# A change to a kernel

A Trainium2 kernel in raw Bass. Each change is traced through the code before it is run; then its result is given, and at the end why.

## The inputs

The reference program's inputs, by name, type and shape:

~~~text
x: float32 [6250, 256]
src: int32 [106250]
dst: int32 [106250]
edge_attr_16: float32 [106250, 16]
edge_attr_4: float32 [106250, 4]
edge_attr_64: float32 [106250, 64]
L0_gnn_W_up0: float32 [64, 64]
L0_gnn_W_up1: float32 [64, 64]
L0_gnn_M1: float32 [16, 64]
L0_gnn_M2: float32 [64, 64]
L0_gnn_M3: float32 [64, 64]
L0_gnn_M4: float32 [64, 256]
L0_gnn_W_lin0: float32 [64, 64]
L0_gnn_W_lin1: float32 [64, 64]
L0_gnn_Wsc0: float32 [64, 64]
L0_gnn_Wsc1: float32 [64, 64]
L0_gnn_Wc0: float32 [64, 5]
L0_gnn_Wc1: float32 [64, 4]
L0_gnn_WB0: float32 [64, 64]
L0_gnn_WB1: float32 [64, 64]
L0_gnn_gamma0: float32 [64]
L0_gnn_beta0: float32 [64]
L0_gnn_gamma1: float32 [64]
L1_gnn_W_src: float32 [256, 256]
L1_gnn_gamma: float32 [256]
L1_gnn_beta: float32 [256]
L2_gnn_W: float32 [256, 256]
L2_gnn_W_e: float32 [64, 256]
L2_gnn_att_src: float32 [8, 32]
L2_gnn_att_dst: float32 [8, 32]
L2_gnn_att_edge: float32 [8, 32]
L2_gnn_bias: float32 [256]
L2_gnn_gamma: float32 [256]
L2_gnn_beta: float32 [256]
L3_gnn_W: float32 [256, 256]
L3_gnn_att_src: float32 [8, 32]
L3_gnn_att_dst: float32 [8, 32]
L3_gnn_bias: float32 [256]
L3_gnn_gamma: float32 [256]
L3_gnn_beta: float32 [256]
~~~

## The kernel

This version passes the check below. Parts that the changes do not touch are left out, as marked.

~~~python
from contextlib import ExitStack
import numpy as np
import concourse.bass as bass
from concourse import mybir
F32 = mybir.dt.float32
BF16 = mybir.dt.bfloat16
I32 = mybir.dt.int32
ALU = mybir.AluOpType
ACT = mybir.ActivationFunctionType
AX = mybir.AxisListType
DVE = mybir.EngineType.DVE
PE = mybir.EngineType.PE
ds = bass.ds
P = 128
N, E, D = 6250, 106250, 256
# ... lines 16 to 21 left out
ST = ET + NT
# ... lines 23 to 25 left out
H, CH = 8, 32
HW = CH + 1
TW = H * HW
# ... lines 29 to 34 left out
U = 16
NB = ST // U
# ... lines 37 to 43 left out
HQ = H // 4
# ... lines 45 to 90 left out
def skewed(eng, times, ahead, behind):
    ahead(0, 0, 0)
    for t in range(1, 4):
        ahead(t, t % 2, t // 2)
        behind(t - 1, (t - 1) % 2, (t - 1) // 2)
    with eng.Fori(2, times // 2) as i:
        ahead(i * 2, 0, i)
        behind(i * 2 - 1, 1, i - 1)
        ahead(i * 2 + 1, 1, i)
        behind(i * 2, 0, i)
    behind(times - 1, 1, times // 2 - 1)
# ... lines 102 to 107 left out
def later(i):
    return not isinstance(i, int) or i > 0
def known(eng, value):
    return value if isinstance(value, int) else eng.lower_val(value)
def reach(eng, sem, value):
    if not isinstance(value, int) or value > 0:
        eng.wait_ge(sem, value)
# ... lines 115 to 120 left out
class Projection:
    names = ["w", "fold", "st", "ag", "ep", "sq", "rc", "h", "tr", "ht", "mm", "o", "st0", "st1", "kp", "sum", "sc"]
    def __init__(self, nc, k, tag, s, es, outputs, width, split=False, att=None, self_score=False):
        self.nc, self.k, self.outputs, self.split, self.att, self.self_score = nc, k, outputs, split, att, self_score
        self.S = {n: s[tag + n] for n in self.names}
        def sb(name, shape):
            return es.enter_context(nc.sbuf_tensor(tag + name, shape, F32))
# ... lines 128 to 142 left out
        self.psT = es.enter_context(nc.psum_tensor(tag + "psT", [P, 2, 512], F32))
# ... lines 144 to 152 left out
        nc, S, b = self.nc, self.S, t % 2
# ... lines 154 to 165 left out
    def norm(self, v, t):
        nc, S, k, at = self.nc, self.S, self.k, slice(t * G, (t + 1) * G)
# ... lines 168 to 173 left out
        nc, S, k = self.nc, self.S, self.k
# ... lines 175 to 185 left out
    def turn(self, pe, n):
        pe.wait_ge(self.S["h"], n + 1)
        reach(pe, self.S["ht"], n - 1)
        for q in range(2):
            ins = self.nc.tensor.transpose(self.psT[:, n % 2, q * P:(q + 1) * P], self.h[:, n % 2, q * P:(q + 1) * P],
                                           self.k.ident[:, :])
        ins.then_inc(self.S["tr"], 1)
    def copy(self, eng, n, scalar=False):
        eng.wait_ge(self.S["tr"], n + 1)
        reach(eng, self.S["mm"], n - 1)
        to, of = self.hT[:, n % 2, :, :].rearrange("p q c -> p (q c)"), self.psT[:, n % 2, 0:2 * P]
# ... lines 197 to 213 left out
        nc, S, t = self.nc, self.S, n // G
# ... lines 215 to 236 left out
        nc, S, w = self.nc, self.S, self.w
# ... lines 238 to 254 left out
    def scores(self, v):
# ... lines 256 to 270 left out
def prepare(nc, k, load_weights):
# ... lines 272 to 276 left out
    with es:
        S = {n: s["prep_" + n] for n in names + soft}
        def sb(name, shape, dt=F32):
            return es.enter_context(nc.sbuf_tensor("prep_" + name, shape, dt))
# ... lines 281 to 308 left out
        use = sb("use", [P, Z])
# ... lines 310 to 320 left out
        by = sb("by", [NB, 5, U])
        lastp = sb("lastp", [NB, 1])
        big2 = sb("big2", [NB, NT])
        ct = sb("ct", [NB, 1])
        heads = sb("heads", [NB, HD])
        usew = sb("usew", [NB, P])
# ... lines 327 to 335 left out
        def _(sp):
# ... lines 337 to 369 left out
            sp.dma_start(lastp[1:NB, :], k.meta[2, 0:ST].rearrange("(b u) -> b u", u=U)[0:NB - 1, U - 1:U],
# ... lines 371 to 383 left out
        def _(g):
# ... lines 385 to 396 left out
            c.inc(g.memset(k.ident[:, :], 0.0))
# ... lines 398 to 401 left out
            c.inc(g.affine_select(out=k.ident[:, :], in_=k.ident[:, :], compare_op=ALU.not_equal, fill=1.0,
# ... lines 403 to 450 left out
        def _(pe):
            def turned():
                pe.wait_ge(S["gs"], 1)
                for m in range(Z):
                    nc.tensor.transpose(ps[m // 4][:, m % 4 * P:(m % 4 + 1) * P], srcf[:, m, :], k.ident[:, :])
                pe.wait_ge(S["sc"], 1)
                for m in range(Z):
                    nc.tensor.transpose(ps[2 + m // 4][:, m % 4 * P:(m % 4 + 1) * P], rel[:, m, :], k.ident[:, :])
                pe.wait_ge(S["mt"], 1)
                nc.tensor.transpose(ps[1][0:4 * Z, 3 * P:4 * P], meta[:, :, :].rearrange("p a m -> p (a m)"),
                                    k.ident[:, :]).then_inc(S["tr"], 1)
            def turned2():
                pe.wait_ge(S["mt"], 2)
                nc.tensor.transpose(ps[0][0:2 * Z, 0:P], meta2[:, :, :].rearrange("p a m -> p (a m)"), k.ident[:, :]
                                    ).then_inc(S["tr"], 1)
            def turned3():
                pe.wait_ge(S["ct"], 2)
                nc.tensor.transpose(ps[2][0:1, 0:NB], ct[:, :], k.ident[0:NB, 0:NB])
                nc.tensor.transpose(ps[2][:, 64:64 + NB], usew[:, :], k.ident[0:NB, 0:NB]).then_inc(S["tr"], 1)
# ... lines 470 to 473 left out
            turned()
            pe.wait_ge(pj.S["w"], 16 * 8)
            for n in range(NT + 1):
                if n < NT:
                    pj.turn(pe, n)
# ... lines 479 to 485 left out
        def _(v):
# ... lines 487 to 597 left out
            for a in range(2):
                rows_ = heads[:, a * HQ * K:(a + 1) * HQ * K].rearrange("b (h u) -> b h u", u=K)
                nc.vector.tensor_copy(rows_[:, :, 1 - a:K - a], each(by[:, 3 + a, :], 1, [NB, HQ, U])).then_inc(S["cv"], 1)
            step(nc.vector.tensor_tensor(big2[:, 1:NT], lastp[:, :].broadcast_to([NB, NT - 1]), thr[0:NB, 1:NT], ALU.is_ge))
# ... lines 602 to 604 left out
            nc.vector.tensor_scalar(heads[:, 2 * HQ * K:2 * HQ * K + P], k.iota[0:NB, :], lastp[:, 0:1], None,
                                    ALU.is_equal).then_inc(S["cv"], 1)
            nc.vector.tensor_scalar(heads[:, HD - 1:HD], by[:, 0, 0:1], -1.0, None, ALU.is_ge).then_inc(S["cv"], 1)
            step(nc.vector.tensor_copy(usew[:, :].rearrange("b (h u) -> b h u", u=U), each(by[:, 2, :], 1, [NB, H, U])))
# ... lines 609 to 612 left out
            c.inc(nc.vector.memset(nt[:, NB - 1:NB, U], 0))
            c.inc(nc.vector.tensor_copy(nt[:, 0:NB - 1, U], ps[2][0:1, 1:NB]))
            step(nc.vector.tensor_copy(k.mask[:, :], ps[2][:, 64:64 + NB]))
            project(THIRD, NT)
def project(nc, k, tag, load_weights, weight_loads, outputs, width, att=None, self_score=False):
    es, s = scope(nc, [tag + n for n in Projection.names])
    with es:
        pj = Projection(nc, k, tag, s, es, outputs, width, att=att, self_score=self_score)
        S = pj.S
# ... lines 622 to 639 left out
        def _(pe):
# ... lines 641 to 643 left out
            for n in range(NT + 1):
                if n < NT:
                    pj.turn(pe, n)
# ... lines 647 to 649 left out
        def _(v):
# ... lines 651 to 664 left out
            if att:
                pj.keep(v, NG - 1)
                pj.scores(v)
def aggregate(nc, k, tag, w_e, att_edge):
# ... lines 669 to 671 left out
    with es:
        S = {n: s[tag + n] for n in names + ["gat0", "gat1", "gat2", "gat3"]}
        def sb(name, shape, dt=F32):
            return es.enter_context(nc.sbuf_tensor(tag + name, shape, dt))
        def pt(name, shape):
            return es.enter_context(nc.psum_tensor(tag + name, shape, F32))
# ... lines 678 to 710 left out
        def _(sp):
# ... lines 712 to 714 left out
            def load(t, c, i, left):
# ... lines 716 to 721 left out
                if left and not (isinstance(t, int) and t == NF - 1):
# ... lines 723 to 743 left out
        def _(pe):
            def turn(t, b, n):
                pe.wait_ge(f_sem[b], n * 16 + (32 if isinstance(t, int) and t == NF - 1 else 16))
                reach(pe, S["fe"], t)
                for j in range(EU // 2):
                    nc.tensor.transpose(psF[:, j * P:(j + 1) * P],
                                        f[b][:, 2 * j:2 * j + 2, :].rearrange("p u f -> p (u f)"), k.ident[:, :])
# ... lines 751 to 754 left out
            def sums(t, b, half):
                reach(pe, S["acc"], t * U2 + Q * (half - 1))
                to = psA[:, half]
                for n in range(Q):
                    u = half * Q + n
                    if n == 3:
                        ins = nc.tensor.matmul(to[:, 2, 0:W], sel[b][:, u, :], rows[b][:, u, :], start=True, stop=True)
                        continue
                    for o in range(2):
                        ins = nc.tensor.matmul(to[:, o, n * HALF:(n + 1) * HALF], sel[b][:, u, :],
                                               rows[b][:, u, o * HALF:(o + 1) * HALF], start=True, stop=True)
                return ins
            def multiply(t, c, i, left):
                b, n = c % 4, turns(c, i)
                if left:
                    turn(t, b, n)
                pe.wait_ge(S["sel"], t + 1)
                pe.wait_ge(r_sem[b], n * per + per)
                sums(t, b, 0).then_inc(S["ha"], 1)
                ins = sums(t, b, 1)
                if not isinstance(t, int) or 1 <= t <= NF:
# ... lines 776 to 781 left out
        def _(a):
# ... lines 783 to 804 left out
            def body(t, c, i, left):
                if left:
                    leave(t, c % 4, turns(c, i))
                if not (isinstance(t, int) and t >= NB2 - 2):
                    one_hot(t + 2, (c + 2) % 4)
                if not isinstance(t, int) or 1 <= t <= NF:
# ... lines 811 to 817 left out
        def _(v):
# ... lines 819 to 831 left out
            def add(t, c, i, left):
# ... lines 833 to 835 left out
                for half in range(2):
                    v.wait_ge(S["hb" if half else "ha"], t + 1)
                    of = psA[:, half]
                    for n in range(Q):
# ... lines 840 to 847 left out
                        if u == 0 and isinstance(t, int) and t == 0:
# ... lines 849 to 856 left out
def convolve(nc, k, tag):
    names = ["idx0", "idx1", "lr0", "lr1", "ls0", "ls1", "w", "wf", "sel", "z", "sk", "y", "x", "msg", "mm", "acc",
             "rt", "rx", "m1", "a1", "m2", "a2", "m3", "a3", "tp", "cl", "go"]
# ... lines 860 to 863 left out
    with es:
        S = {n: s[tag + n] for n in names + gats}
        def sb(name, shape, dt=F32):
            return es.enter_context(nc.sbuf_tensor(tag + name, shape, dt))
        def pt(name, shape):
            return es.enter_context(nc.psum_tensor(tag + name, shape, F32))
# ... lines 870 to 886 left out
        psT = pt("psT", [P, 2, 2, 2, D])
# ... lines 888 to 900 left out
        def is_one(t):
            return not isinstance(t, int) or t < NBC
# ... lines 903 to 942 left out
        def _(a):
            def stage(q, t, b):
                n, free = (("rt", "m1"), ("m1", "m2"), ("m2", "m3"), ("m3", None))[q]
# ... lines 946 to 953 left out
            def spread(t, b, i, m):
# ... lines 955 to 957 left out
                reach(a, S["msg"], t * 2 + (m - 1))
# ... lines 959 to 1007 left out
        def _(pe):
            pe.wait_ge(S["w"], 16 * (UC + 6))
            pe.wait_ge(S["wf"], 4)
            def turn(t, b, i):
                pe.wait_ge(lr_sem[b], i * 16 + 16)
                reach(pe, S["a3"], t - 1)
                nc.tensor.transpose(psM[:, b, 0:P], rbf[b][:, :, :].rearrange("p u f -> p (u f)"), k.ident[:, :]
                                    ).then_inc(S["rt"], 1)
            def layer(q, t, b):
                before, out = (("rx", "m1"), ("a1", "m2"), ("a2", "m3"))[q - 1]
                pe.wait_ge(S[before], t + 1)
# ... lines 1019 to 1026 left out
            def last_layer(t, b, m):
                if m == 0:
                    pe.wait_ge(S["a3"], t + 1)
                reach(pe, S["msg"], t * 2 + (m - 1))
                for q in range(2):
                    for u in range(2):
                        half = slice(u * C, u * C + C)
                        ins = nc.tensor.matmul(psT[:, m, u, q, :], r3[b][half, (2 * m + q) * P:(2 * m + q + 1) * P],
                                               m4[half, :], start=True, stop=True)
                ins.then_inc(S["tp"], 1)
            def multiply(t, b, m):
                pe.wait_ge(S["msg"], t * 2 + (m + 1))
# ... lines 1039 to 1051 left out
            for t in range(2):
                turn(t, t, 0)
# ... lines 1054 to 1056 left out
            turn(2, 0, 1)
            turn(3, 1, 1)
# ... lines 1059 to 1062 left out
            def body(t, b, i):
# ... lines 1064 to 1075 left out
                if is_one(t + 4):
                    turn(t + 4, b, i + 2)
            batches(pe, body)
        @block.vector
        def _(v):
# ... lines 1081 to 1090 left out
            def products(t, b, i, m):
                x = rows[b][:, m, :, :].rearrange("p n (k c) -> p n k c", c=C)
                tp = psT[:, m, :, :, :].rearrange("p u q (k c) -> p (u q) k c", c=C)
# ... lines 1094 to 1108 left out
                nc.vector.tensor_tensor(pr[:, 1, :, 0, :], tp[:, :, 3, :], zs[:, :, 0, :], ALU.mult).then_inc(S["msg"], 1)
# ... lines 1110 to 1113 left out
            def add(t, m, at):
                for q in range(2):
                    v.wait_ge(S["mm"], t * 4 + (2 * m + q + 1))
                    for u in range(2):
# ... lines 1118 to 1120 left out
                        if isinstance(t, int) and t + m + q + u == 0:
# ... lines 1122 to 1126 left out
            def body(t, b, i):
                first = isinstance(t, int) and t == 0
                products(t, b, i, 0)
                at = [None] * 4 + list(tiles_of(0, 4)) if first else list(tiles_of(t * UC - 4, UC))
                if not first:
# ... lines 1132 to 1139 left out
def contract(nc, k, tag):
    names = ["w", "skip0", "skip1", "tr", "at", "lin", "a", "sq", "c", "b", "out", "o"]
    es, s = scope(nc, [tag + n for n in names])
    with es:
        S = {n: s[tag + n] for n in names}
        def sb(name, shape):
            return es.enter_context(nc.sbuf_tensor(tag + name, shape, F32))
        def pt(name, shape):
            return es.enter_context(nc.psum_tensor(tag + name, shape, F32))
# ... lines 1149 to 1158 left out
        q0 = sb("q0", [P, 512])
        q1 = sb("q1", [P, 512])
        B = sb("B", [P, 2, 4, 512])
        psT = pt("psT", [P, 2, 512])
# ... lines 1163 to 1166 left out
        sides = (slice(0, C), slice(C, P))
# ... lines 1168 to 1173 left out
        def shape(g):
            return slice(0, C * len(halves(g))), slice(0, P * len(four(g, 0)))
# ... lines 1176 to 1187 left out
        def _(pe):
            def turn(g, h):
                reach(pe, S["at"], 2 * g + h)
                for j, t in enumerate(four(g, h)):
                    for q in range(2):
                        ins = nc.tensor.transpose(psT[:, q, j * P:(j + 1) * P], k.acc[:, t, q * P:(q + 1) * P],
                                                  k.ident[:, :])
                ins.then_inc(S["tr"], 1)
# ... lines 1196 to 1217 left out
            for g in range(NQ + 1):
                if g < NQ:
                    for h in halves(g):
                        turn(g, h)
# ... lines 1222 to 1227 left out
        def _(a):
# ... lines 1229 to 1232 left out
            def leave(g, h):
# ... lines 1234 to 1236 left out
                for q in range(2):
                    ins = nc.scalar.activation(aT[h][:, q, cols], psT[:, q, cols], ACT.Copy)
# ... lines 1239 to 1254 left out
        def _(v):
# ... lines 1256 to 1262 left out
            def polynomials(g):
                rows, cols = shape(g)
                b = g % 2
                a0, w, p0, p1 = A[rows, b, 0, cols], vv[rows, cols], q0[rows, cols], q1[rows, cols]
# ... lines 1267 to 1304 left out
def batch_norm(nc, k, tag, gammas, betas, vectors, ptag, load_weights, outputs, att=None):
# ... lines 1306 to 1309 left out
    with es:
        S = {n: s[tag + n] for n in names}
        if not vectors:
            S |= {f"g{b}": s[f"{tag}g{b}"] for b in range(2)}
        def sb(name, shape):
            return es.enter_context(nc.sbuf_tensor(tag + name, shape, F32))
        score = [] if vectors else [sb(f"score{b}", [P, H * P]) for b in range(2)]
# ... lines 1317 to 1335 left out
        def _(sp):
# ... lines 1337 to 1340 left out
            if not vectors:
                for m in range(Z):
                    b = m % 2
                    sp.wait_ge(S[f"g{b}"], 16 * (m // 2 + 1))
                    sp.dma_start(k.edge_steps[m * P:(m + 1) * P, :], score[b][:, :]).then_inc(S[f"e{b}"], 16)
# ... lines 1346 to 1350 left out
        if not vectors:
            @block.gpsimd
            def _(g):
                for m in range(Z):
                    b = m % 2
                    reach(g, S[f"e{b}"], 16 * (m // 2))
                    g.indirect_dma_start(score[b][:, :], None, k.edge_tab,
# ... lines 1358 to 1390 left out
        def _(pe):
            def total(t, b, i, more):
                if not vectors:
                    pe.wait_ge(S["y"], t + 1)
                first = t == 0
                for g in range(G):
                    n = LN if t * G + g == NT - 1 else P
                    ins = nc.tensor.matmul(ps[:, 0, 0:D], k.ones[0:n, :], row(t * G + g)[0:n, :], start=first and g == 0,
                                           stop=not more and g == G - 1)
# ... lines 1400 to 1402 left out
            def total2(t, b, i, more):
                pe.wait_ge(S["sq"], t + 1)
                first = t == 0
                for g in range(G):
                    n = LN if t * G + g == NT - 1 else P
                    ins = nc.tensor.matmul(ps[:, 1, 0:D], k.ones[0:n, :], sq[0:n, b, g, :], start=first and g == 0,
                                           stop=not more and g == G - 1)
# ... lines 1410 to 1415 left out
            for n in range(NT + 1):
                if n < NT:
                    pj.turn(pe, n)
# ... lines 1419 to 1421 left out
        def _(v):
# ... lines 1423 to 1447 left out
                nc.vector.tensor_tensor(out, out, each(mean[:, 0:wd]), ALU.subtract).then_inc(S["d"], 1)
            for t in range(NG):
                center(t, t % 2, t // 2)
            if att:
                pj.fold(v)
            v.wait_ge(S["sum2"], NG)
            if vectors:
                three = ps[:, 1, C:D].rearrange("p (x c) -> p c x", x=3)
                nc.vector.tensor_reduce(std[:, 0:C], three, AX.X, ALU.add).then_inc(S["r"], 1)
                nc.vector.tensor_scalar(scale[:, 0:C], ps[:, 1, 0:C], 1.0 / N, EPS, ALU.mult, ALU.add).then_inc(S["r"], 1)
                v.wait_ge(S["r"], 2)
                nc.vector.tensor_scalar(scale[:, C:D].rearrange("p (x c) -> p x c", x=3),
                                        std[:, 0:C].unsqueeze(1).broadcast_to([P, 3, C]),
                                        1.0 / (3.0 * N), EPS, ALU.mult, ALU.add).then_inc(S["r"], 2)
            else:
                nc.vector.tensor_scalar(scale[:, :], ps[:, 1, 0:D], 1.0 / N, EPS, ALU.mult, ALU.add).then_inc(S["r"], 4)
            v.wait_ge(S["sd"], 1)
            v.wait_ge(S["row"], 16 * (len(gammas) + len(betas)))
            nc.vector.reciprocal(scale[:, :], std[:, :]).then_inc(S["r"], 1)
            v.wait_ge(S["r"], 5)
            nc.vector.tensor_tensor(scale[:, :], scale[:, :], gamma[:, :], ALU.mult).then_inc(S["r"], 1)
            v.wait_ge(S["r"], 6)
            v.wait_ge(S["d"], NG)
            def apply(t, b, i):
                reach(v, S["x"], t - 1)
                nc.vector.tensor_tensor(tt[:, b], group(t), each(scale[:, :]), ALU.mult).then_inc(S["t"], 1)
            def residual(t, b, i):
                v.wait_ge(S["t"], t + 1)
                nc.vector.tensor_tensor(tt[:, b, :, 0:wd], tt[:, b, :, 0:wd], each(beta[:, 0:wd]), ALU.add).then_inc(S["u"], 1)
                v.wait_ge(S["u"], t + 1)
                x = k.x[:, t * G:(t + 1) * G, :]
                if vectors:
                    nc.vector.tensor_tensor(x[:, :, 0:C], x[:, :, 0:C], tt[:, b, :, 0:C], ALU.add)
                    xv = x[:, :, C:D].rearrange("p g (c x) -> p g x c", x=3)
                    nc.vector.tensor_tensor(xv, xv, tt[:, b, :, C:D].rearrange("p g (x c) -> p g x c", x=3),
                                            ALU.add).then_inc(S["x"], 1)
                else:
                    nc.vector.scalar_tensor_tensor(out=x, in0=tt[:, b], scalar=0.0, in1=x, op0=ALU.max,
                                                   op1=ALU.add).then_inc(S["x"], 1)
            apply(0, 0, 0)
            for t in range(NG + 3):
                if t + 1 < NG:
                    apply(t + 1, (t + 1) % 2, (t + 1) // 2)
                if t < NG:
                    residual(t, t % 2, t // 2)
                    v.wait_ge(S["x"], t + 1)
                    pj.moments(v, t)
                if 1 <= t <= NG:
                    pj.norm(v, t - 1)
                if att and t >= 3:
                    pj.keep(v, t - 3)
            if att:
# ... lines 1500 to 1506 stand in the diff
        S = {n: s[tag + n] for n in names + ["ga0", "ga1", "ga2"]}
        RW = TW + (H if own else 0)
        K = U + 1
        HU = H * U
        Q = U // 4
        HALF = RW // 2
        def sb(name, shape, dt=F32):
            return es.enter_context(nc.sbuf_tensor(tag + name, shape, dt))
        def pt(name, shape):
            return es.enter_context(nc.psum_tensor(tag + name, shape, F32))
        idx = [sb(f"idx{b}", [P, U], I32) for b in range(3)]
        rows = [sb(f"rows{b}", [P, U, RW]) for b in range(3)]
        bc = sb("bc", [P, U * P], BF16)
        ln = [sb(f"ln{b}", [HU, LW], BF16) for b in range(3)]
        LU = LW if own else LW - P
        hd = [sb(f"hd{b}", [P, HD]) for b in range(3)]
        ae = [sb(f"ae{b}", [HU, P]) for b in range(3)] if edge else None
        oneT = sb("oneT", [P, U * P], BF16)
        sel = sb("sel", [P, U, P])
        z = sb("z", [P, H, U])
        zz = sb("zz", [HU, P])
        sc = sb("sc", [HU, P])
        fwd = sb("fwd", [HU, P])
        loc = sb("loc", [HU, P])
        m1 = sb("m1", [HU, P])
        mx = sb("mx", [HU, P])
        df = sb("df", [HU, P])
        tf = sb("tf", [P, HQ, K])
        tb = sb("tb", [P, HQ, K])
        of = sb("of", [P, HQ, K])
        ob = sb("ob", [P, HQ, K])
        cf = sb("cf", [HU, 32])
        cb = sb("cb", [HU, 32])
        arg = sb("arg", [P, HQ])
        al = sb("al", [P, HQ])
        ratio = sb("ratio", [P, 4, HQ])
        quad = sb("quad", [P, 4])
        if own:
            me = sb("me", [HU, P])
        psE = pt("psE", [P, 512])
        psT = pt("psT", [HU, 512])
# ... lines 1548 to 1555 stand in the diff
        def summed(eng, t, q):
            signal, more = quarter[q]
            reach(eng, signal, t + more)
        @block.sync
        def _(sp):
            def indices(t, b, i):
                if later(i):
                    sp.wait_ge(gas[b], i * full)
                sp.dma_start(idx[b][:, :], k.src_of[:, ds(t * U, U)]).then_inc(ix[b], 16)
            def load(t, b, i):
                if not (isinstance(t, int) and t == NB - 1):
                    indices(t + 1, (b + 1) % 3, i + (b + 1) // 3)
                reach(sp, S["oh"], t)
                sp.dma_start(bc[:, :], k.dst_rows[ds(t * U, U)].rearrange("t e -> (t e)").partition_broadcast(P)
                             ).then_inc(S["bc"], 16)
                if later(i):
                    sp.wait_ge(S["d"], t - 2)
                sp.dma_start(ln[b][:, 0:LU], k.lines[ds(t * U, U), 0:LU].unsqueeze(0).broadcast_to([H, U, LU])
                             ).then_inc(lns[b], 16)
                if edge:
                    sp.dma_start(ae[b][:, :], k.edge_steps[ds(t * U, U), :].rearrange("u (h e) -> h u e", h=H)
                                 ).then_inc(aes[b], 16)
                if later(i):
                    sp.wait_ge(S["dt"], t - 2)
                sp.dma_start(hd[b][:, :], k.heads[ds(t, 1), :].broadcast_to([P, HD])).then_inc(hds[b], 16)
            indices(0, 0, 0)
            triples(sp, NB, load)
        @block.gpsimd
# ... lines 1584 to 1590 stand in the diff
                        g.sem_inc(S["go"], 1)
                    g.indirect_dma_start(rows[b][:, u, 0:TW], None, k.sender_rows,
                                         bass.IndirectOffsetOnAxis(ap=idx[b][:, u:u + 1], axis=0)
                                         ).then_inc(gas[b], 16)
            triples(g, NB, gather)
        @block.tensor
        def _(pe):
            def tiles_of(t):
                return nc.values_load_multi_w_load_instructions(
                    k.node_of[0:1, ds(t * KP, U)], engines=[PE], min_val=0, max_val=NT - 1,
                    skip_runtime_bounds_check_because="made in prepare() from counts of at most NT - 1")[1]
            def spread(t, at):
                pe.wait_ge(S["oh"], t + 1)
                reach(pe, S["z"], t)
                for u in range(U):
                    ins = nc.tensor.matmul(psE[:, u * 3 * H:(u + 1) * 3 * H], oneT[:, u * P:(u + 1) * P],
                                           wide(k.recv[:, ds(at[u], 1), :]), start=True, stop=True)
                ins.then_inc(S["sp"], 1)
            def sums(t, b, q):
                half = q // 2
                if q % 2 == 0:
                    pe.wait_ge(S["msg"], t * 2 + (half + 1))
                    pe.wait_ge(S["sel"], t * 2 + (half + 1))
                reach(pe, S["acc"], t * U + Q * (q - 1))
                to = psA[:, q % 2]
                for n in range(Q):
                    u = q * Q + n
                    if n == 3:
                        ins = nc.tensor.matmul(to[:, 2, 0:RW], sel[:, u, :], rows[b][:, u, :], start=True, stop=True)
                        continue
                    for o in range(2):
                        ins = nc.tensor.matmul(to[:, o, n * HALF:(n + 1) * HALF], sel[:, u, :],
                                               rows[b][:, u, o * HALF:(o + 1) * HALF], start=True, stop=True)
# ... lines 1624 to 1640 stand in the diff
            def body(t, b, i):
                before = (b - 1) % 3
                first = isinstance(t, int) and t == 0
# ... lines 1644 to 1653 stand in the diff
                factors(t, b, i)
# ... lines 1655 to 1660 stand in the diff
            for q in range(4):
                sums(NB - 1, (NB - 1) % 3, q).then_inc(quarter[q][0], 1)
        @block.scalar
        def _(a):
            def one_hot(t, half):
                u0 = half * (U // 2)
                if not (isinstance(t, int) and t == 0):
                    summed(a, t - 1, half * 2 + 1)
                for u in range(u0, u0 + U // 2):
                    ins = nc.scalar.activation(sel[:, u, :], k.iota[:, :], ACT.Abs, bias=k.dst_in[:, ds(t * U + u, 1)],
                                               scale=-1.0)
                ins.then_inc(S["c"], 1)
                a.wait_ge(S["c"], t * 2 + (half + 1))
                part = sel[:, u0:u0 + U // 2, :]
                nc.scalar.activation(part, part, ACT.Relu, bias=k.ones[:, 0:1], scale=-1.0).then_inc(S["sel"], 1)
            def body(t, b, i):
                if not (isinstance(t, int) and t == 0):
                    one_hot(t - 1, 1)
                a.wait_ge(S["arg"], t + 1)
                reach(a, S["rt"], t)
                nc.scalar.activation(al[:, :], arg[:, :], ACT.Exp).then_inc(S["al"], 1)
                a.wait_ge(S["dt"], t + 1)
                by = rows[b][:, :, 0:TW].rearrange("p u (h c) -> p h u c", c=HW)[:, :, :, CH]
                if own:
                    nc.scalar.activation(rows[b][:, :, TW:RW].rearrange("p u h -> p h u"),
                                         psT[:, others].rearrange("p (h u) -> p h u", h=H), ACT.Copy)
                nc.scalar.activation(by, psT[:, turned].rearrange("p (h u) -> p h u", h=H), ACT.Exp)
                nc.scalar.activation(psT[:, turned], psT[:, turned], ACT.Exp).then_inc(S["w"], 1)
                one_hot(t, 0)
            triples(a, NB, body)
            one_hot(NB - 1, 1)
        @block.vector
        def _(v):
            for t_ in (tb, of):
                nc.vector.memset(t_[:, :, :], LOW).then_inc(S["init"], 1)
            for q in range(4):
                nc.vector.tensor_scalar(quad[:, q:q + 1], k.lane[:, 0:1], float(32 * q), None, ALU.is_equal
                                        ).then_inc(S["init"], 1)
            nc.vector.memset(k.acc[:, :, :], 0.0).then_inc(S["init"], 1)
            v.wait_ge(S["init"], 7)
            def transpose_hot(t, b, i):
                v.wait_ge(S["bc"], t * 16 + 16)
                reach(v, S["sp"], t)
                nc.vector.tensor_scalar(oneT[:, :], bc[:, :], k.lane[:, 0:1], None, ALU.is_equal
                                        ).then_inc(S["oh"], 1)
            def score(t, b, i):
                v.wait_ge(gas[b], i * full + full)
                v.wait_ge(S["sp"], t + 1)
                reach(v, S["zt"], t)
                a_src = rows[b][:, :, 0:TW].rearrange("p u (h c) -> p h u c", c=HW)[:, :, :, CH]
                part = psE[:, 0:U * 3 * H].rearrange("p (u q h) -> p q h u", q=3, h=H)
                nc.vector.tensor_tensor(z[:, :, :], a_src, part[:, 0], ALU.add).then_inc(S["v"], 1)
                v.wait_ge(S["v"], t * 13 + 1)
                nc.vector.tensor_tensor(z[:, :, :], z[:, :, :], part[:, 1], ALU.add).then_inc(S["v"], 1)
                v.wait_ge(S["v"], t * 13 + 2)
                nc.vector.tensor_tensor(z[:, :, :], z[:, :, :], part[:, 2], ALU.add).then_inc(S["z"], 1)
            def within(t, b, i):
                v.wait_ge(S["zt"], t + 1)
                v.wait_ge(lns[b], i * 16 + 16)
# ... lines 1720 to 1729 stand in the diff
                v.wait_ge(S["v"], t * 13 + 4)
                nc.vector.tensor_tensor_scan(fwd[:, :], ln[b][:, pen], sc[:, :], LOW, ALU.add, ALU.max
                                             ).then_inc(S["v"], 1)
                v.wait_ge(S["v"], t * 13 + 5)
                nc.vector.tensor_tensor_scan(loc[:, ::-1], ln[b][:, nextp][:, ::-1], fwd[:, ::-1], LOW, ALU.add, ALU.max
                                             ).then_inc(S["loc"], 1)
            def between(t, b, i):
                def line(t_):
                    return t_[:, :, :].rearrange("p h u -> p (h u)")
                nc.vector.tensor_copy(tf[:, :, 0], of[:, :, U]).then_inc(S["v"], 1)
                v.wait_ge(S["loc"], t + 1)
                nc.vector.transpose(tf[:, :, 1:K], loc[:, P - 1:P].broadcast_to([HU, 32])).then_inc(S["v"], 1)
                nc.vector.transpose(tb[:, :, 0:U], loc[:, 0:1].broadcast_to([HU, 32])).then_inc(S["v"], 1)
                v.wait_ge(hds[b], i * 16 + 16)
                v.wait_ge(S["v"], t * 13 + 8)
                nc.vector.tensor_tensor_scan(line(ob)[:, ::-1], hd[b][:, HQ * K:2 * HQ * K][:, ::-1], line(tb)[:, ::-1],
                                             LOW, ALU.add, ALU.max).then_inc(S["v"], 1)
                nc.vector.tensor_tensor_scan(line(of), hd[b][:, 0:HQ * K], line(tf), LOW, ALU.add, ALU.max
                                             ).then_inc(S["lev"], 1)
                v.wait_ge(S["v"], t * 13 + 9)
                nc.vector.transpose(cb[:, :], ob[:, :, 1:K]).then_inc(S["v"], 1)
                reach(v, S["al"], t)
                nc.vector.tensor_tensor(arg[:, :], tf[:, :, 0], ob[:, :, 0], ALU.subtract).then_inc(S["v"], 1)
                v.wait_ge(S["lev"], t + 1)
                nc.vector.transpose(cf[:, :], of[:, :, 0:U]).then_inc(S["v"], 1)
                v.wait_ge(S["v"], t * 13 + 11)
                nc.vector.tensor_scalar(arg[:, :], arg[:, :], 0.0, hd[b][:, HD - 1:HD], ALU.min, ALU.mult
                                        ).then_inc(S["arg"], 1)
            def rate(t, b, i):
                v.wait_ge(S["al"], t + 1)
                nc.vector.scalar_tensor_tensor(out=ratio[:, :, :], in0=al[:, :].unsqueeze(1).broadcast_to([P, 4, HQ]),
                                               scalar=-1.0, in1=quad[:, :].unsqueeze(2).broadcast_to([P, 4, HQ]),
                                               op0=ALU.add, op1=ALU.mult).then_inc(S["rt"], 1)
            def differ(t, b, i):
                v.wait_ge(S["v"], t * 13 + 12)
                reach(v, S["dt"], t)
                nc.vector.scalar_tensor_tensor(out=m1[:, :], in0=ln[b][:, pref], scalar=cf[:, 0:1], in1=loc[:, :],
                                               op0=ALU.add, op1=ALU.max).then_inc(S["v"], 1)
                v.wait_ge(S["v"], t * 13 + 13)
                nc.vector.scalar_tensor_tensor(out=mx[:, :], in0=ln[b][:, suf], scalar=cb[:, 0:1], in1=m1[:, :],
                                               op0=ALU.add, op1=ALU.max).then_inc(S["mx"], 1)
                v.wait_ge(S["mx"], t + 1)
                if own:
                    nc.vector.tensor_tensor(me[:, :], ln[b][:, last], mx[:, :], ALU.mult)
                nc.vector.tensor_tensor(df[:, :], sc[:, :], mx[:, :], ALU.subtract).then_inc(S["d"], 1)
            def weigh(t, b, i):
                v.wait_ge(S["w"], t + 1)
                weight = psT[:, turned].rearrange("p (h u) -> p u h", h=H)
                for half in range(2):
                    u = slice(half * (U // 2), (half + 1) * (U // 2))
                    r = rows[b][:, u, 0:TW].rearrange("p u (h c) -> p u h c", c=HW)
                    nc.vector.tensor_tensor(r[:, :, :, 0:CH], r[:, :, :, 0:CH],
                                            weight[:, u, :].unsqueeze(3).broadcast_to([P, U // 2, H, CH]), ALU.mult
                                            ).then_inc(S["msg"], 1)
            def add(t, at, q):
                summed(v, t, q)
                of = psA[:, q % 2]
                for n in range(Q):
                    u = q * Q + n
                    ready = known(v, t * U + u if u else t + 1)
                    to = wide(k.acc[:, ds(at[u], 1), :])
                    if n == 3:
                        ins = nc.vector.tensor_tensor(to, to, of[:, 2, 0:RW], ALU.add)
                    else:
                        to = to.rearrange("p (o d) -> p o d", o=2)
                        ins = nc.vector.tensor_tensor(to, to, of[:, 0:2, n * HALF:(n + 1) * HALF], ALU.add)
                    if u:
                        ins._wait_ge(S["acc"], ready)
                    else:
                        ins._wait_ge(S["rs"], ready)
                    ins.then_inc(S["acc"], 1)
            def rescale(t, at):
                v.wait_ge(S["w"], t + 1)
                v.wait_ge(S["acc"], t * U)
                to = wide(k.acc[:, ds(at[U], 1), 0:TW]).rearrange("p (h c) -> p h c", c=HW)
                nc.vector.scalar_tensor_tensor(out=to, in0=psT[:, factor].unsqueeze(2).broadcast_to([P, H, HW]),
                                               scalar=1.0, in1=to, op0=ALU.add, op1=ALU.mult).then_inc(S["rs"], 1)
            def tiles_of(t):
                return nc.values_load_multi_w_load_instructions(
                    k.node_of[0:1, ds(t * KP, K)], engines=[DVE], min_val=0, max_val=NT - 1,
# ... lines 1810 to 1822 stand in the diff
                between(t, b, i)
                if not first:
                    add(t - 1, at, 1)
                differ(t, b, i)
                rate(t, b, i)
                if first:
                    v.sem_inc(S["rs"], 1)
                else:
# ... lines 1831 to 1836 stand in the diff
            for q in range(4):
                add(NB - 1, at, q)
            v.wait_ge(S["acc"], ST)
def attend(nc, k, tag, bias, gamma, beta, own, out=None):
    names = ["row", "ld0", "ld1", "h", "d", "ex", "t", "y", "sa", "ag", "ep", "sq", "sh", "n", "u", "x", "s0", "s1", "ag2", "gm"]
    es, s = scope(nc, [tag + n for n in names])
    with es:
        S = {n: s[tag + n] for n in names}
        def sb(name, shape):
            return es.enter_context(nc.sbuf_tensor(tag + name, shape, F32))
        AWD = TW + (H if own else 0)
        NK = (G + 1) // 2
        bias_row = sb("bias", [1, 2, D])
        gamma_row = sb("gamma", [P, D])
        beta_row = sb("beta", [P, D])
        rden = sb("rden", [P, NT, H])
        m = sb("m", [P, 2, G, D])
        h = sb("h", [P, 2, G, D])
        y = sb("y", [P, 2, G, D])
        raw = sb("raw", [P, G, 6])
        mv = sb("mv", [P, 2, G, 2])
        var = sb("var", [P, 2, G])
        std = sb("std", [P, 2, G])
        rst = sb("rst", [P, 2, G])
        shf = sb("shf", [P, 2, G])
        if own:
            mine = sb("mine", [P, 2, G, TW])
            alone = sb("alone", [P, NT])
            last = sb("last", [P, NT, H])
            top = sb("top", [P, NT, H])
            ex = sb("ex", [P, 2, NT, H])
        psY = es.enter_context(nc.psum_tensor(tag + "psY", [P, 2, NK, 2, D], F32))
        block = es.enter_context(nc.Block())
        sums = k.acc[:, :, 0:TW].rearrange("p n (h c) -> p n h c", c=HW)
        def group(t):
            return slice(t * G, (t + 1) * G)
        def spread(per_node, t):
            return per_node[:, group(t), :].unsqueeze(3).broadcast_to([P, G, H, CH])
        def by_head(t):
            return t.rearrange("p g (h c) -> p g h c", c=CH)
        def each(row):
            return row[:, :].unsqueeze(1).broadcast_to([P, G, D])
        @block.sync
        def _(sp):
            for n in range(2):
                sp.dma_start(bias_row[0:1, n, :], bias.unsqueeze(0)).then_inc(S["row"], 16)
            for dst, a in ((gamma_row, gamma), (beta_row, beta)):
                sp.dma_start(dst[:, :], a.partition_broadcast(P)).then_inc(S["row"], 16)
            for t in range(NG):
                if own:
                    reach(sp, S["h"], t - 1)
                    sp.dma_start(mine[:, t % 2], tiles(k.sender_rows[t * G * P:(t + 1) * G * P, :])
                                 ).then_inc(S[f"ld{t % 2}"], 16)
# ... lines 1890 to 1898 left out
        def _(pe):
            pe.wait_ge(S["row"], 64)
            for t in range(NG):
# ... lines 1902 to 1904 left out
                for n in range(NK):
                    two = slice(2 * n, min(2 * n + 2, G))
                    w = two.stop - two.start
                    to = psY[:, t % 2, n, 0:w, :].rearrange("p g d -> p (g d)")
                    nc.tensor.matmul(to, k.ident[:, :], wide(m[:, t % 2, two, :]), start=True, stop=False)
                    nc.tensor.matmul(to, k.ident[:, :], wide(h[:, t % 2, two, :]), start=False, stop=False)
# ... lines 1911 to 1938 left out
        def _(v):
            if own:
                den = sums[:, :, :, CH]
# ... lines 1942 to 1957 left out
                factor = ex[:, 0]
            else:
                nc.vector.tensor_scalar(rden[:, :, :], sums[:, :, :, CH], 1e-16, None, ALU.add).then_inc(S["d"], 1)
# ... lines 1961 to 1963 left out
                factor = rden
            v.wait_ge(S["row"], 64)
            def mean(t):
# ... lines 1967 to 1971 left out
                nc.vector.tensor_tensor(by_head(m[:, t % 2]), sums[:, group(t), :, 0:CH], spread(factor, t), ALU.mult
# ... lines 1973 to 2012 left out
def build(nc, ins, out):
# ... lines 2014 to 2028 left out
    k.heads = dram("heads", [NB, HD])
# ... lines 2030 to 2033 left out
    with ExitStack() as es:
        def sb(name, shape, dt=F32):
            return es.enter_context(nc.sbuf_tensor(name, shape, dt))
# ... lines 2037 to 2041 left out
        k.node_of = sb("node_of", [1, NB * KP], I32)
        k.tile_of = sb("tile_of", [P, Z], I32)
        k.mask = sb("mask", [P, NB])
        k.ident = sb("ident", [P, P])
# ... lines 2046 to 2100 left out
~~~

## The check

Each version is built for the chip and then run in the instruction-level simulator with its race detector on. The run must end, and the outputs must be finite and agree with the reference within bounds. A version can fail by a data race, a semaphore race, a deadlock, NaN or inf, wrong values, a read of memory that it has not written, or a refusal by the build. The simulator fills memory that was never written with NaN and refuses most reads of bytes that still belong to an earlier tile.

## Change 1, to the kernel above

~~~diff
--- before.py
+++ after.py
@@ -1500,7 +1500,7 @@
                 pj.scores(v)
 def gat(nc, k, tag, edge, own):
     names = ["ix0", "ix1", "ix2", "ln0", "ln1", "ln2", "hd0", "hd1", "hd2", "ae0", "ae1", "ae2", "bc",
-             "init", "oh", "z", "zt", "loc", "q1", "q2", "lev", "arg", "rt", "al", "rs", "d", "dt", "w",
+             "init", "oh", "z", "zt", "loc", "q0", "q1", "q2", "lev", "arg", "rt", "al", "rs", "d", "dt", "w",
              "msg", "sel", "acc", "c", "v", "mx", "go", "sp"]
     es, s = scope(nc, [tag + n for n in names], [(tag + f"ga{b}", k.gathered.pop()) for b in range(3)])
     with es:
@@ -1548,8 +1548,8 @@
         psA = pt("psA", [P, 2, 3, 512])
         block = es.enter_context(nc.Block())
         ix, lns, hds, aes, gas = ([S[n + str(b)] for b in range(3)] for n in ("ix", "ln", "hd", "ae", "ga"))
-        quarter = [(S["zt"], 2), (S["q1"], 1), (S["q2"], 1), (S["dt"], 2)]
-        turned, others, factor = slice(0, P), slice(P, 2 * P), slice(3 * P, 3 * P + H)
+        quarter = [(S["q0"], 1), (S["q1"], 1), (S["q2"], 1), (S["dt"], 2)]
+        scores, others, turned, factor = slice(0, P), slice(P, 2 * P), slice(2 * P, 3 * P), slice(3 * P, 3 * P + H)
         full = 16 * U
         pen, pref, suf = slice(0, P), slice(P + 1, 2 * P + 1), slice(2 * P + 1, 3 * P + 1)
         nextp, last = slice(1, P + 1), slice(3 * P + 1, LW)
@@ -1584,7 +1584,7 @@
         def _(g):
             def gather(t, b, i):
                 g.wait_ge(ix[b], i * 16 + 16)
-                behind = {0: (S["dt"], t - 1), 5: (S["zt"], t), 9: (S["q1"], t - 1), 12: (S["dt"], t)}
+                behind = {0: (S["dt"], t - 1), 5: (S["zt"], t), 9: (S["q1"], t - 1), 14: (S["dt"], t)}
                 for u in range(U):
                     if u in behind:
                         reach(g, *behind[u])
@@ -1624,17 +1624,18 @@
                 return ins
             def turn(t):
                 pe.wait_ge(S["z"], t + 1)
-                reach(pe, S["msg"], t * 2)
-                reach(pe, S["rs"], t)
-                nc.tensor.transpose(psT[:, turned], z[:, :, :].rearrange("p h u -> p (h u)"), k.ident[:, :]
+                reach(pe, S["loc"], t)
+                nc.tensor.transpose(psT[:, scores], z[:, :, :].rearrange("p h u -> p (h u)"), k.ident[:, :]
                                     ).then_inc(S["zt"], 1)
             def factors(t, b, i):
                 pe.wait_ge(S["rt"], t + 1)
+                reach(pe, S["rs"], t)
                 pe.wait_ge(hds[b], i * 16 + 16)
                 nc.tensor.matmul(psT[:, factor], hd[b][:, 2 * HQ * K:2 * HQ * K + P],
                                  ratio[:, :, :].rearrange("p q h -> p (q h)"), start=True, stop=True)
             def back(t):
                 pe.wait_ge(S["d"], t + 1)
+                reach(pe, S["msg"], t * 2)
                 if own:
                     nc.tensor.transpose(psT[:, others], me[:, :], k.ident[:, :])
                 nc.tensor.transpose(psT[:, turned], df[:, :], k.ident[:, :]).then_inc(S["dt"], 1)
@@ -1644,10 +1645,10 @@
                 last_one = isinstance(t, int) and t == NB - 1
                 if not last_one:
                     at = tiles_of(t + 1)
-                if not first:
-                    sums(t - 1, before, 0)
-                turn(t)
-                if not first:
+                if first:
+                    turn(0)
+                else:
+                    sums(t - 1, before, 0).then_inc(S["q0"], 1)
                     sums(t - 1, before, 1).then_inc(S["q1"], 1)
                     sums(t - 1, before, 2).then_inc(S["q2"], 1)
                     sums(t - 1, before, 3)
@@ -1655,6 +1656,7 @@
                 back(t)
                 if not last_one:
                     spread(t + 1, at)
+                    turn(t + 1)
             pe.wait_ge(S["init"], 7)
             spread(0, tiles_of(0))
             triples(pe, NB, body)
@@ -1720,10 +1722,10 @@
                 useless = k.mask[:, ds(t, 1)]
                 if edge:
                     v.wait_ge(aes[b], i * 16 + 16)
-                    nc.vector.scalar_tensor_tensor(out=zz[:, :], in0=psT[:, turned], scalar=useless, in1=ae[b][:, :],
+                    nc.vector.scalar_tensor_tensor(out=zz[:, :], in0=psT[:, scores], scalar=useless, in1=ae[b][:, :],
                                                    op0=ALU.add, op1=ALU.add).then_inc(S["v"], 1)
                 else:
-                    nc.vector.tensor_scalar(zz[:, :], psT[:, turned], useless, None, ALU.add).then_inc(S["v"], 1)
+                    nc.vector.tensor_scalar(zz[:, :], psT[:, scores], useless, None, ALU.add).then_inc(S["v"], 1)
                 v.wait_ge(S["v"], t * 13 + 3)
                 nc.vector.scalar_tensor_tensor(out=sc[:, :], in0=zz[:, :], scalar=0.2, in1=zz[:, :], op0=ALU.mult,
                                                op1=ALU.max).then_inc(S["v"], 1)
@@ -1810,13 +1812,15 @@
                     skip_runtime_bounds_check_because="made in prepare() from counts of at most NT - 1")[1]
             def body(t, b, i):
                 first = isinstance(t, int) and t == 0
+                last_one = isinstance(t, int) and t == NB - 1
+                after, more = (b + 1) % 3, i + (b + 1) // 3
                 if first:
                     transpose_hot(0, 0, 0)
+                    score(0, 0, 0)
                 else:
                     at = tiles_of(t - 1)
-                score(t, b, i)
-                if not (isinstance(t, int) and t == NB - 1):
-                    transpose_hot(t + 1, (b + 1) % 3, i + (b + 1) // 3)
+                if not last_one:
+                    transpose_hot(t + 1, after, more)
                 within(t, b, i)
                 if not first:
                     add(t - 1, at, 0)
@@ -1831,6 +1835,8 @@
                     add(t - 1, at, 2)
                     add(t - 1, at, 3)
                     rescale(t, at)
+                if not last_one:
+                    score(t + 1, after, more)
                 weigh(t, b, i)
             triples(v, NB, body)
             at = tiles_of(NB - 1)
~~~

### Trace

1. The hunks, in order.
- H1: new semaphore `q0`.
- H2: `quarter[0]` becomes `(S["q0"], 1)`; in `psT`, `scores` is columns 0:128 and `turned` moves to 256:384; `others` (128:256) and `factor` (384:392) stay.
- H3: the gather's wait `(S["dt"], t)` moves from `u` 12 to `u` 14.
- H4: `turn` writes `psT[:, scores]` and waits on `loc` in place of `msg` and `rs`; `factors` gains `rs >= t`; `back` gains `msg >= t*2`.
- H5: `turn(0)` only in the first trip; `sums(t-1, before, 0)` increments `q0`.
- H6: `turn(t + 1)` ends the TensorE body.
- H7: `within` reads `psT[:, scores]`.
- H8, H9: `score(0)` in the first trip; `score(t + 1)` comes before `weigh(t)`.

2. Bank layout. `psT = pt("psT", [HU, 512])` is fp32, 512 x 4 = 2048 bytes per partition, one bank. `HU = H * U` = 8 x 16 = 128 partitions, so all four quadrants. All four slices lie in this bank. The Trainium skill, "PSUM — Partial Sum Buffer", states that two engines on one bank and quadrant at once collide even on disjoint columns, and that guards must go by bank and quadrant, not by address. Every pair of `psT` accesses from different engines therefore needs a semaphore chain.

3. New order of work. TensorE body t: sums(t-1, 0..3), factors(t), back(t), spread(t+1), turn(t+1). VectorE body t: transpose_hot(t+1), within(t), add 0, between(t), add 1, differ(t), rate(t), add 2, add 3, rescale(t), score(t+1), weigh(t).

4. Is `turn(t+1)` ordered against `weigh(t)`? Trip 0, after `back(0)` raises `dt` to 1:
- TensorE: `spread(1)` waits `oh >= 2`, `z >= 1`, and raises `sp` to 2.
- VectorE: `score(1)` waits for `gas[1]`, `sp >= 2`, `zt >= 1`; its third add raises `z` to 2.
- TensorE: `turn(1)` has `pe.wait_ge(S["z"], t + 1)`, `z >= 2`, and `reach(pe, S["loc"], t)`, `loc >= 1`, which `within(0)` met long before. The transpose into columns 0:128 is released by `z` = 2.
- VectorE: the next function is `weigh(0)`: `v.wait_ge(S["w"], t + 1)`, then two `tensor_tensor` instructions read `psT[:, turned]`, columns 256:384, all 128 partitions.

`weigh(0)` waits on nothing that `turn(1)` raises (`zt`), and `turn(1)` waits on nothing that `weigh(0)` raises (`msg`). The removed `reach(pe, S["msg"], t * 2)` was that link: `turn(1)` needed `msg >= 2`. It now stands in `back`, which guards only `back(1)`. Both accesses follow the same event, the end of `score(1)`. A TensorE write and a VectorE read share one bank with no order between them. The bytes differ, so this is a bank conflict, not a stale value.

5. Later trips. At t = 3, `turn(4)` needs `z >= 5`, `loc >= 4`; `weigh(3)` needs `w >= 4`: the same gap. At t = NB-1 `last_one` skips `turn`, so that trip alone is free of it.

6. ScalarE against `turn(1)` in trip 0. After `a.wait_ge(S["dt"], t + 1)` ScalarE reads `psT[:, turned]` and rewrites it with `ACT.Exp`, raising `w` to 1. In the first trip VectorE runs `v.sem_inc(S["rs"], 1)` instead of `rescale`, so no wait on `w` precedes `score(1)`. The chain back(0), spread(1), score(1), turn(1) never passes through `w`. That is a second unordered pair on the bank. From trip 1 on, `rescale(t)` has `v.wait_ge(S["w"], t + 1)` before `score(t+1)`, which shuts this pair.

7. Same bytes of `scores`. `turn(t+1)` overwrites what `within(t)` read. That read feeds `zz`, `sc`, `fwd`, `loc` through waits `v >= t*13+3, +4, +5`, and `loc >= t+1` is what `turn(t+1)` takes. First read: `within(0)` waits `zt >= 1`, raised by `turn(0)`. Written before read, and ordered.

8. `turned` and `factor`. `back(t)` waits `msg >= 2t`, so `weigh(t-1)` is done. It writes `turned` before ScalarE's first read via `dt`. `factors(t)` waits `rs >= t+...`: `rs` is 1 after trip 0 and t+1 after `rescale(t)`, so `rs >= t` covers `rescale(t-1)`'s read; the removed wait of `turn` asked the same. `within(t)` waits `zt >= t+1`, and `weigh(t-1)` precedes `rate(t)` and its `rt` on the way to `factors(t)`. These hold.

9. Counts on `v`. Per trip: `score` 2, `within` 3, `between` 7, `differ` 1, total 13, matching `t * 13`. `score(t+1)` now follows `differ(t)` and precedes `within(t+1)`, so the sequence of increments is unchanged: `score(1)` brings 14 and 15, and waits `1*13+1` = 14 and 15.

10. `q0`. `add(t-1, at, 0)` calls `summed(v, t-1, 0)`, `q0 >= t`; `sums(t-1, 0)` in body t is increment number t. The tail `sums(NB-1, q=0)` gives NB, and `add(NB-1, 0)` waits NB. `zt` now ends at NB with no tail increment; the largest printed wait is `within(NB-1)`, `zt >= NB`. The counts match.

11. Gather waits. `gather(t)` refills `rows[b]` of batch t-3, read by `sums(t-3, q)` in body t-2. `u` 0: `dt >= t-1` is `back(t-2)`, issued after those four sums on TensorE. The Trainium skill, "TensorE: Matmul & The Clock Gate", states that matmuls end in program order and that a transpose is a matmul, so all sixteen rows are free at `u` 0. Moving `dt >= t` from 12 to 14 only changes pacing.

12. Does a cycle form? `score(t+1)` in VectorE body t needs `gather(t+1)` complete: `dt >= t+1` from `back(t)`, `zt >= t+1` from `turn(t)`, `q1 >= t`. `back(t)` needs `d >= t+1`, `msg >= 2t`, and `factors(t)` needs `rt >= t+1`, `rs >= t`, all raised earlier on VectorE. `sums(t-1, 3)` needs `acc` after add 1, before `differ`. `spread(t+1)` needs `oh >= t+2` from the top of body t; `transpose_hot(t+1)` needs `sp >= t+1` and `bc`, whose `load(t+1)` needs `oh >= t+1`, `d >= t-1`. `turn(0)` needs `z >= 1` from `score(0)`. `sums(t, 0)` needs `msg` from `weigh(t)`, which needs only `w`. Every wait points backward.

13. `z` and `psE`. `score(t+1)` waits `zt >= t+1` before overwriting `z`. `spread(t+1)` waits `z >= t+1`, after `score(t)` has read `psE`. Operands keep their engines and memories; no allocation is added.

14. Weighing. Counts, first writes and progress all close. What stays open is the `psT` bank: `turn(1)` against ScalarE's `Exp` in trip 0, and `turn(t+1)` against `weigh(t)` in every trip but the last. No semaphore orders either pair on any schedule, and in step 4 both sides are released by the same instruction. The forecast is a failure by PSUM bank conflict in trip 0 of the first `gat` call; the doubt is whether the detector counts disjoint columns of one bank.

Verdict before the run: it fails with a data race (chance of passing: 12 in 100).

### Result

The version failed with a data race.

~~~text
PsumBankConflict: PSUM bank conflict (core 0): PE WRITE(g2psT) and the earlier DVE READ(g2psT) both use PSUM bank 1, partitions 0-31, and nothing orders them: the earlier instruction is DVE instruction #3976 and engine PE is only synchronized with DVE instructions through #3974.
Prior Instruction I-13170 : DVE TensorTensor out=[dt.float32@g2rows0_set+2112:[[4224, 128], [33, 64], [1, 32]]] in=[dt.float32@g2rows0_set+2112:[[4224, 128], [33, 64], [1, 32]], dt.float32@g2psT_set+264:[[512, 128], [1, 8], [16, 8], [0, 32]]] op=AluOpType.mult  update:S[g2msg]++1
Current Instruction I-11454 :  PE Matmult wait:S[g2loc]>=1 out=[dt.float32@g2psT_set:[[512, 128], [1, 128]]] in=[dt.float32@ident_set:[[128, 128], [1, 128]], dt.float32@g2z_set:[[128, 128], [1, 128]]] start_tensor_calc=True stop_tensor_calc=True is_transpose=True tile_size=(128, 128) tile_position=(0, 0)  update:S[g2zt]++1
~~~

## Trying a fix

Step 4 found it: PE's write is `turn(t + 1)` into `g2psT` (`g2loc`, `g2zt`), and DVE #3976 is `weigh(t)`'s second half, with PE synchronized only through #3974. Step 6's pair shares the cause. `psE` has columns 384:512 spare; moving `scores` there keeps the early turn.

~~~diff
--- before.py
+++ after.py
@@ -1550,5 +1550,5 @@
         ix, lns, hds, aes, gas = ([S[n + str(b)] for b in range(3)] for n in ("ix", "ln", "hd", "ae", "ga"))
         quarter = [(S["q0"], 1), (S["q1"], 1), (S["q2"], 1), (S["dt"], 2)]
-        scores, others, turned, factor = slice(0, P), slice(P, 2 * P), slice(2 * P, 3 * P), slice(3 * P, 3 * P + H)
+        scores, others, turned, factor = slice(3 * HU, 3 * HU + P), slice(P, 2 * P), slice(2 * P, 3 * P), slice(3 * P, 3 * P + H)
         full = 16 * U
         pen, pref, suf = slice(0, P), slice(P + 1, 2 * P + 1), slice(2 * P + 1, 3 * P + 1)
@@ -1626,5 +1626,5 @@
                 pe.wait_ge(S["z"], t + 1)
                 reach(pe, S["loc"], t)
-                nc.tensor.transpose(psT[:, scores], z[:, :, :].rearrange("p h u -> p (h u)"), k.ident[:, :]
+                nc.tensor.transpose(psE[:, scores], z[:, :, :].rearrange("p h u -> p (h u)"), k.ident[:, :]
                                     ).then_inc(S["zt"], 1)
             def factors(t, b, i):
@@ -1723,8 +1723,8 @@
                 if edge:
                     v.wait_ge(aes[b], i * 16 + 16)
-                    nc.vector.scalar_tensor_tensor(out=zz[:, :], in0=psT[:, scores], scalar=useless, in1=ae[b][:, :],
+                    nc.vector.scalar_tensor_tensor(out=zz[:, :], in0=psE[:, scores], scalar=useless, in1=ae[b][:, :],
                                                    op0=ALU.add, op1=ALU.add).then_inc(S["v"], 1)
                 else:
-                    nc.vector.tensor_scalar(zz[:, :], psT[:, scores], useless, None, ALU.add).then_inc(S["v"], 1)
+                    nc.vector.tensor_scalar(zz[:, :], psE[:, scores], useless, None, ALU.add).then_inc(S["v"], 1)
                 v.wait_ge(S["v"], t * 13 + 3)
                 nc.vector.scalar_tensor_tensor(out=sc[:, :], in0=zz[:, :], scalar=0.2, in1=zz[:, :], op0=ALU.mult,
~~~

In `psE`, `turn(t + 1)` follows `score(t + 1)`'s reads through `z` and `within(t)` through `loc`; `spread(t + 1)` follows `within(t)` through `d` in `back(t)`. ScalarE never touches that bank. In `psT`, `rt` orders `factors(t)` after `weigh(t-1)`. Columns end exactly at 512, no allocation or count changes, and every matmul there starts and stops alone. The remaining risk is a second fault that the conflict hid, perhaps in the gather waits; passing is likely. Chance of passing: 86 in 100.

The patched version passed the check.

The run confirms that the check finds no fault once `turn` writes and `within` reads `psE[:, scores]`; it reported nothing on ScalarE's pair before, and the patched version was not run on a chip. The patch cures the fault: the two sides no longer share a bank, and the early `turn(t + 1)` and `score(t + 1)` stay. It adds no wait and gives up only the spare columns of `psE`.

## Why change 1 failed

The Trainium skill, "PSUM — Partial Sum Buffer", gives the deciding rule: two engines on one bank and quadrant at once collide even on disjoint columns. Before the change `reach(pe, S["msg"], t * 2)` in `turn` held each transpose behind the last `weigh`, and with it behind ScalarE's `Exp`, which `weigh` awaits through `w`.

On a chip an overlap raises `PSUM_COLLISION` and can corrupt the weights read (not run).

The trace in hindsight. Step 4 decided it, resting on the bank count of step 2: it named `turn(1)` against `weigh(0)` and the moved `msg` wait. Step 8 misquotes one wait, "`factors(t)` waits `rs >= t+...`"; the code waits `rs >= t`, the value its reasoning then uses. Step 14's "first `gat` call" rested on left-out lines: the message names tag `g2`, and the order of calls is not printed. The result settles the doubt of step 14: the detector counts disjoint columns of one bank. The ScalarE pair of step 6 holds by the code but was not reported; the patched version does not have it.

To carry over. When an access to a PSUM tile is moved earlier, even to columns of its own, check whether it shares a 2 KiB bank and a 32-partition quadrant with what another engine still reads or writes, and whether a wait removed from it was the only order against those accesses.
